# A change to a kernel

A Trainium2 kernel in raw Bass. Each change is traced through the code before it is run; then its result is given, and at the end why.

## The inputs

From the reference program:

~~~python
kernel_name = 'mk_adj_resnorm_d1_adj_r2_8797a3'
_drawn_inputs = setup_inputs
def setup_inputs(seed: int=0):
    np.random.seed(seed)
    _w = jnp.asarray
    def _rec_inputs():
        import jax
        import jax.numpy as jnp
        _gk = jax.random.key(seed)
        x = -0.0002928 + 1 * jax.random.normal(jax.random.fold_in(_gk, 1), (8, 1024, 128), jnp.float32)
        _w = (1.0 + jnp.arange(1024, dtype=jnp.float32)) ** (-0.5)
        _w = _w / _w.mean()
        _pij = jnp.clip(0.0078125 * _w[:, None] * _w[None, :], 0.0, 1.0)
        _a = jax.random.uniform(jax.random.fold_in(_gk, 2), (8, 1024, 1024)) < _pij
        _af = _a.astype(jnp.float32)
        adj = _af
        _nm = jnp.ones((8, 1024), dtype=bool)
        nodemask = jnp.where(_nm, 1.0, 0.0).astype(jnp.float32)
        return (x, adj, nodemask)
    x, adj, nodemask = _rec_inputs()
    def _L0_gnn_setup():
        import jax, jax.numpy as jnp
        import numpy as np
        B, N, C, L = (32, 512, 128, 4)
        def _gru_cell(m, h, w_ih, w_hh, b_ih, b_hh):
            gx = m @ w_ih.T + b_ih
            gh = h @ w_hh.T + b_hh
            xr, xz, xn = jnp.split(gx, 3, axis=-1)
            hr, hz, hn = jnp.split(gh, 3, axis=-1)
            r = jax.nn.sigmoid(xr + hr)
            z = jax.nn.sigmoid(xz + hz)
            n = jnp.tanh(xn + r * hn)
            return (1.0 - z) * n + z * h
        key = jax.random.key(seed)
        ks = jax.random.split(key, 8)
        x = jax.random.normal(ks[0], (B, N, C), dtype=jnp.float32)
        adj = jax.random.randint(ks[1], (B, N, N), 0, 2).astype(jnp.float32)
        mask = jnp.ones((B, N), dtype=jnp.float32)
        s = 1.0 / np.sqrt(C)
        weight = jax.random.uniform(ks[2], (L, C, C), minval=-s, maxval=s, dtype=jnp.float32)
        w_ih = jax.random.uniform(ks[3], (L, 3 * C, C), minval=-s, maxval=s, dtype=jnp.float32)
        w_hh = jax.random.uniform(ks[4], (L, 3 * C, C), minval=-s, maxval=s, dtype=jnp.float32)
        b_ih = jax.random.uniform(ks[5], (L, 3 * C), minval=-s, maxval=s, dtype=jnp.float32)
        b_hh = jax.random.uniform(ks[6], (L, 3 * C), minval=-s, maxval=s, dtype=jnp.float32)
        return {'x': x, 'adj': adj, 'mask': mask, 'weight': weight, 'w_ih': w_ih, 'w_hh': w_hh, 'b_ih': b_ih, 'b_hh': b_hh}
    _L0_gnn_all = _L0_gnn_setup()
    _L0_gnn_in = {k: v for k, v in _L0_gnn_all.items() if k in ('weight', 'w_ih', 'w_hh', 'b_ih', 'b_hh')}
    del _L0_gnn_all
    return {'x': x, 'adj': adj, 'nodemask': nodemask, 'L0_gnn_weight': _L0_gnn_in['weight'], 'L0_gnn_w_ih': _L0_gnn_in['w_ih'], 'L0_gnn_w_hh': _L0_gnn_in['w_hh'], 'L0_gnn_b_ih': _L0_gnn_in['b_ih'], 'L0_gnn_b_hh': _L0_gnn_in['b_hh']}
def setup_inputs(seed=0):
    import zlib
    import numpy as np
    out = dict(_drawn_inputs(seed))
    spreads = {}
    factors = {}
    for name, (base, spread) in spreads.items():
        noise = np.random.default_rng([zlib.crc32(name.encode()), seed]).standard_normal(out[name].shape)
        drawn = base * np.exp(spread * noise) if base else spread * noise
        out[name] = jnp.asarray(drawn.astype(out[name].dtype))
    for name, factor in factors.items():
        out[name] = (out[name] * factor).astype(out[name].dtype)
    return out
~~~

## The kernel

This version passes the check below. Parts that the changes do not touch are left out, as marked.

~~~python
from contextlib import ExitStack
import concourse.bass as bass
from concourse import mybir
F32 = mybir.dt.float32
F32R = mybir.dt.float32r
I32 = mybir.dt.int32
U16 = mybir.dt.uint16
BF16 = mybir.dt.bfloat16
ALU = mybir.AluOpType
ACT = mybir.ActivationFunctionType
AX = mybir.AxisListType
P = 128
EPS = 1e-5
def gnn_kernel(nc, x, adj, nodemask, weight, w_ih, w_hh, b_ih, b_hh, out):
    B, N, C = x.shape
    L = weight.shape[0]
    NB = N // P
    H = N // 2
    HB = NB // 2
    G = 3
    PAIRS = B // 2
    STEPS = 2 * L
    HS = 2 * STEPS
    HS_IN = HS - 4
    ctx = ExitStack()
    with ctx:
        def sb(name, shape, dt=F32):
            return ctx.enter_context(nc.sbuf_tensor(name, shape, dt))
        def sem(name):
            return ctx.enter_context(nc.semaphore(name))
# ... lines 31 to 35 left out
        nat_lo = sb("nat_lo", [P, 2, NB, C], F32R)
        hT = sb("hT", [P, 2, N])
        hT_hi = sb("hT_hi", [P, 2, N], F32R)
        hT_lo = sb("hT_lo", [P, 2, N], F32R)
        S_hi = sb("S_hi", [P, 2, H], F32R)
        S_lo = sb("S_lo", [P, 2, H], F32R)
        work = sb("work", [P, 4, 2, H])
        r_sb, z_sb, t_sb, n_sb = (work[:, i] for i in range(4))
        wx_hi = sb("wx_hi", [P, L, G * C], F32R)
        wx_lo = sb("wx_lo", [P, L, G * C], F32R)
        wh_hi = sb("wh_hi", [P, L, G * C], F32R)
        wh_lo = sb("wh_lo", [P, L, G * C], F32R)
        ident = sb("ident", [P, P])
        ones = sb("ones", [P, 1])
        act_scratch = sb("act_scratch", [P, 1])
        bias = sb("bias", [P, 2, L * G])
        bsum = sb("bsum", [P, L * G])
        mask = sb("mask", [P, B * NB])
        low = sb("low", [P, N], I32)
        lowf = sb("lowf", [P, 1])
        low_sums = sb("low_sums", [P, B * NB])
        low_words = sb("low_words", [P, N], BF16)
        flag = sb("flag", [P, 1], I32)
        stats = sb("stats", [P, NB, 6])
        mv = sb("mv", [P, 2, NB, 2])
        vare = sb("vare", [P, 2, NB])
        mhalf = sb("mhalf", [P, NB])
        rstd = sb("rstd", [P, 2, NB])
        shift = sb("shift", [P, 2, NB])
        p_S = [ctx.enter_context(nc.psum_tensor(f"p_S{h}", [P, H], F32)) for h in range(2)]
        p_r = ctx.enter_context(nc.psum_tensor("p_r", [P, H], F32))
        p_z = ctx.enter_context(nc.psum_tensor("p_z", [P, H], F32))
        p_hn = ctx.enter_context(nc.psum_tensor("p_hn", [P, H], F32))
        p_xn = ctx.enter_context(nc.psum_tensor("p_xn", [P, H], F32))
        p_tr = [ctx.enter_context(nc.psum_tensor(f"p_tr{h}", [P, HB, P], F32)) for h in range(2)]
        p_start = [(p_r, p_z), (p_hn, p_xn), (p_r, p_z), (p_hn, p_xn)]
        p_rows = p_start[L - 1][1][:, G * C:]
        Q = P // 32
        bounce = nc.dram_tensor("bounce", [2, P, H], F32, kind="Internal").ap()
        turned = work[:, 0]
        back = low[:, :].bitcast(F32).rearrange("p (h q j c) -> p h q j c", h=2, q=Q, j=HB)
        def natural(t, s, h):
            return t[:, s, h * HB:(h + 1) * HB].rearrange("p j (q c) -> p q j c", q=Q)
        def flat(t):
            return t[:, :, :].rearrange("p a b -> p (a b)")
        places_start = [work[:, 0:2].rearrange("p a b c -> p (a b c)")[:, 0:N], hT[:, 1],
                        y[:, 0].rearrange("p a b -> p (a b)"), y[:, 1].rearrange("p a b -> p (a b)")]
        w_nat = [t[:, 0:(1 + 2 * G) * C].rearrange("p (q d) -> p q d", d=C) for t in places_start]
        w_tr = work[:, 2:4].rearrange("p a b c -> p (a b c)")[:, 0:L * (1 + G) * C].rearrange("p (l d) -> p l d", l=L)
        bias_rows, mask_rows = (t[:, N - P:N] for t in places_start[0:2])
        ident_zero = sem("ident_zero")
        ident_made = sem("ident_made")
        rows_in = sem("rows_in")
        w_in = [sem(f"w_in{l}") for l in range(L)]
        start_tr = sem("start_tr")
        start_copied = sem("start_copied")
        start_joined = sem("start_joined")
        start_hi = sem("start_hi")
        start_lo = sem("start_lo")
        rows_out = sem("rows_out")
        adj_loaded = [sem(f"adj_loaded{j}") for j in range(NB)]
        adj_ready = sem("adj_ready")
        adj_checked = sem("adj_checked")
        odd_ready = sem("odd_ready")
        ones_made = sem("ones_made")
        x_loaded = [sem(f"x_loaded{s}") for s in range(2)]
        y_loaded = [sem(f"y_loaded{s}") for s in range(2)]
        out_stored = [sem(f"out_stored{s}") for s in range(2)]
        xnat_hi = sem("xnat_hi")
        xnat_lo = sem("xnat_lo")
        x_tr = sem("x_tr")
        xT_hi = sem("xT_hi")
        xT_done = sem("xT_done")
        xT_whole = sem("xT_whole")
        s_done = sem("s_done")
# ... lines 111 to 164 left out
        CHAIN = 5
# ... lines 166 to 169 left out
        def pairs(eng, body):
            body(0, True, False)
            with eng.Fori(1, PAIRS - 1) as p:
                body(p, False, False)
            body(PAIRS - 1, False, True)
        def general(eng, body, stores=False):
            eng.wait_ge(flag_made, 1)
            inexact = eng.value_load(flag[0:1, 0:1], min_val=0, max_val=1)
            if stores:
                eng.wait_ge(out_stored[0], 16 * PAIRS)
                eng.wait_ge(out_stored[1], 16 * (PAIRS + 2))
            with eng.If(inexact != 0):
                with eng.Fori(0, B) as b:
                    body(b)
                if stores:
                    eng.wait_ge(out_stored[1], 16 * (PAIRS + 2 + B))
        def half(h):
            return slice(h * H, (h + 1) * H)
        def quarter(n):
            return slice(n * H // 2, (n + 1) * H // 2)
        LAST_BLOCKS = (slice(0, HB), slice(HB, HB + HB // 2), slice(HB + HB // 2, NB))
        def wait_adj(eng, graph, j, shared=False):
            if not shared:
                eng.wait_ge(adj_ready, NB * graph + j + 1)
            elif j % 2:
                eng.wait_ge(odd_ready, HB * graph + j // 2 + 1)
            else:
                eng.wait_ge(adj_ready, NB * graph + j + 2)
        def by_gate(t):
            return t.rearrange("c (p q) -> c q p", q=G)
        def by_block(t):
            return t.rearrange("c (q p) -> c q p", q=G)
        def store_last(eng, n):
            eng.wait_ge(y_normed, B - 1 + n)
            eng.dma_start(out_v[B - 1][:, LAST_BLOCKS[n]], y[:, 1, LAST_BLOCKS[n]]).then_inc(out_stored[1], 16)
        block = ctx.enter_context(nc.Block())
        @block.sync
        def _(sp):
            def load_layer(l):
                sp.dma_start(w_nat[l][:, 0], weight[l]).then_inc(w_in[l], 16)
                sp.dma_start(w_nat[l][:, 1:1 + G], w_ih[l].rearrange("(p q) d -> p q d", p=P)).then_inc(w_in[l], 16)
                sp.dma_start(w_nat[l][:, 1 + G:], w_hh[l].rearrange("(p q) d -> p q d", p=P)).then_inc(w_in[l], 16)
            def load_rows():
                sp.dma_start(bias_rows[0:L * G], b_ih.rearrange("l (q p) -> (l q) p", p=P)).then_inc(rows_in, 16)
                sp.dma_start(bias_rows[L * G:2 * L * G], b_hh.rearrange("l (q p) -> (l q) p", p=P)).then_inc(rows_in, 16)
                sp.dma_start(mask_rows[0:B * NB], nodemask.rearrange("b (j p) -> (b j) p", p=P)).then_inc(rows_in, 16)
# ... lines 216 to 226 left out
            def next_adj(p, s, first, last, blocks):
                for j in blocks:
                    if s == 0:
                        sp.wait_ge(adj_checked, NB * (2 * p) + j + 1)
                        if first:
                            wait_adj(sp, 1, j, True)
                    else:
                        wait_adj(sp, 2 * p + 2, j)
                    sp.dma_start(adj_in[:, j], adj_v[0 if last else 2 * p + 2 + s, j]).then_inc(adj_loaded[j], 16)
            def store(p, s):
                sp.wait_ge(y_normed, 2 * p + s + 1)
                sp.dma_start(out_v[2 * p + s], y[:, s]).then_inc(out_stored[s], 16)
            def load_y(p, s, first):
                if not first:
                    sp.wait_ge(out_stored[s], 16 * p)
                sp.dma_start(y[:, s], x_v[2 * p + s]).then_inc(y_loaded[s], 16)
            def send_back(p, g, first):
                for h in range(2):
# ... lines 245 to 253 left out
                    elif g == STEPS - 1:
                        sp.wait_ge(y_added, 4 * p + h + 1)
                    else:
                        sp.wait_ge(nat_split, HS_IN * p + 2 * (g - 1) + h + 1)
                    sp.wait_ge(bounce_out[h], 16 * (STEPS * p + g + 1))
                    sp.dma_start(back[:, h].rearrange("p q j c -> p q (j c)"),
                                 bounce[h].rearrange("(q r) (m f) -> (r m) q f", q=Q, m=Q)).then_inc(bounce_back[h], 16)
            def body(p, first, last):
                for g in range(STEPS):
# ... lines 263 to 268 left out
                    elif g == 4:
                        if first:
                            sp.wait_ge(start_tr, L)
                        else:
                            store(p - 1, 0)
                    elif g == 5:
# ... lines 275 to 279 left out
                    if last:
                        pass
                    elif g == 5:
                        for s in range(2):
                            sp.wait_ge(xnat_lo, 2 * p + s + 1)
                            sp.dma_start(x_in[:, s], x_v[2 * p + 2 + s]).then_inc(x_loaded[s], 16)
                    elif g == STEPS - 2:
                        next_adj(p, 1, first, False, range(0, 2))
                    elif g == STEPS - 1:
                        next_adj(p, 1, first, False, range(2, NB))
            pairs(sp, body)
            sp.wait_ge(y0_normed, 1)
            sp.dma_start(out_v[B - 2], y[:, 0]).then_inc(out_stored[0], 16)
            for n in (0, 2):
                store_last(sp, n)
            def graph(b):
                sp.dma_start(adj_in[:, :, :], adj_v[b].rearrange("j p n -> p j n")).then_inc(g_loaded, 16)
                sp.dma_start(x_in[:, 0], x_v[b]).then_inc(g_loaded, 16)
                sp.wait_ge(out_stored[1], 16 * (PAIRS + 2) + 16 * b)
                sp.dma_start(y[:, 0], x_v[b]).then_inc(g_loaded, 16)
                sp.wait_ge(g_normed, b + 1)
                sp.dma_start(out_v[b], y[:, 0]).then_inc(out_stored[1], 16)
            general(sp, graph, stores=True)
        @block.tensor
        def _(pe):
            pe.wait_ge(ident_made, 1)
            def transpose_weights(l):
                px, ph = p_start[l]
                pe.wait_ge(w_in[l], 48)
                if l >= 2:
                    pe.wait_ge(start_lo, l - 1)
                for q in range(G):
                    nc.tensor.transpose(px[:, q * C:(q + 1) * C], w_nat[l][:, 1 + q], ident[:, :])
                nc.tensor.transpose(px[:, G * C:(G + 1) * C], w_nat[l][:, 0], ident[:, :])
                if l == L - 1:
                    pe.wait_ge(rows_in, 48)
                    nc.tensor.transpose(p_rows[:, 0:2 * L * G], bias_rows[0:2 * L * G],
                                        ident[0:2 * L * G, 0:2 * L * G])
                    nc.tensor.transpose(p_rows[:, 2 * L * G:2 * L * G + B * NB], mask_rows[0:B * NB],
                                        ident[0:B * NB, 0:B * NB])
                for q in range(G):
                    last = nc.tensor.transpose(ph[:, q * C:(q + 1) * C], w_nat[l][:, 1 + G + q], ident[:, :])
                last.then_inc(start_tr, 1)
            def join_weights(l):
                pe.wait_ge(start_copied, l + 1)
                nc.tensor.matmul(p_start[l][0][:, 0:G * C], w_tr[:, l, G * C:], w_tr[:, l, 0:G * C],
                                 start=True, stop=True).then_inc(start_joined, 1)
            def transpose_x(p, s, first):
                pe.wait_ge(x_loaded[s], 16 * (p + 1))
                for h in range(2):
                    if not (first and s == 0):
                        pe.wait_ge(xT_done, 4 * p + 2 * s - 2 + h + 1)
                    for i in range(HB):
                        last = nc.tensor.transpose(p_tr[h][:, i, :], x_in[:, s, h * HB + i], ident[:, :])
                    last.then_inc(x_tr, 1)
            transpose_weights(0)
            transpose_x(0, 0, True)
            join_weights(0)
            def transpose_h(p, g, h):
                pe.wait_ge(h_new, HS * p + 2 * g + h + 1)
                for i in range(HB):
                    n0 = h * H + i * P
                    last = nc.tensor.transpose(p_tr[h][:, i, :], hT[:, g % 2, n0:n0 + P], ident[:, :])
                last.then_inc(h_tr, 1)
            def aggregate(p, g, first):
                l, s = divmod(g, 2)
                if first and l == 0:
                    pe.wait_ge(xnat_lo, s + 1)
                    for j in range(NB):
                        wait_adj(pe, s, j, True)
                        for h in range(2):
                            nc.tensor.matmul(p_S[h][:, :], nat_hi[:, s, j], adj_hi[:, s, j, half(h)],
                                             start=(j == 0), stop=False)
                            last = nc.tensor.matmul(p_S[h][:, :], nat_lo[:, s, j], adj_hi[:, s, j, half(h)],
                                                    start=False, stop=(j == NB - 1))
                            if j == NB - 1:
                                last.then_inc(s_done, 1)
                        if s == 0 and 1 <= j < NB - 1:
                            l_next = (j + 1) // 2
                            if j % 2:
                                transpose_weights(l_next)
                            else:
                                join_weights(l_next)
                    return
                if l == 0:
                    pe.wait_ge(xnat_lo, 2 * p + s + 1)
                for n in range(2):
                    for h in range(2):
                        aggregate_part(p, g, h, n)
# ... lines 369 to 378 left out
                                                stop=(j == NB - 1 and part is nat_lo))
                if n == 1:
                    last.then_inc(s_done, 1)
            def product_high(bank, w, l, q, v, start):
                w_h, w_l = w
                cols = slice(q * C, (q + 1) * C)
                nc.tensor.matmul(bank[:, :], w_h[:, l, cols], v[0], start=start, stop=False)
                nc.tensor.matmul(bank[:, :], w_l[:, l, cols], v[0], start=False, stop=False)
            def product_low(bank, w, l, q, v, stop):
                return nc.tensor.matmul(bank[:, :], w[0][:, l, q * C:(q + 1) * C], v[1], start=False, stop=stop)
            def product(bank, w, l, q, v, start, stop):
                product_high(bank, w, l, q, v, start)
                return product_low(bank, w, l, q, v, stop)
            def gates(p, g, h, first, between=None):
                l, s = divmod(g, 2)
                k = 2 * g + h
                if l == 0:
                    pe.wait_ge(xT_hi, 4 * p + k + 1)
                else:
                    pe.wait_ge(h_hi_made, HS_IN * p + k - 4 + 1)
                state = (hT_hi[:, s, half(h)], hT_lo[:, s, half(h)])
                fed = (S_hi[:, h], S_lo[:, h])
                prior = not (first and k == 0)
                if prior:
                    pe.wait_ge(r_act, HS * p + k)
                product_high(p_r, (wh_hi, wh_lo), l, 0, state, True)
                if l == 0:
                    pe.wait_ge(xT_done, 4 * p + k + 1)
                else:
                    pe.wait_ge(h_split, HS_IN * p + k - 4 + 1)
                product_low(p_r, (wh_hi, wh_lo), l, 0, state, False)
                if prior:
                    pe.wait_ge(z_act, HS * p + k)
                product(p_z, (wh_hi, wh_lo), l, 1, state, True, False)
                if prior:
                    pe.wait_ge(t_mul, HS * p + k)
                product(p_hn, (wh_hi, wh_lo), l, 2, state, True, True).then_inc(hn_done, 1)
                if between is not None:
                    between()
                pe.wait_ge(s_hi_made, HS * p + k + 1)
                product_high(p_r, (wx_hi, wx_lo), l, 0, fed, False)
                pe.wait_ge(s_split, HS * p + k + 1)
                product_low(p_r, (wx_hi, wx_lo), l, 0, fed, True).then_inc(r_done, 1)
                product(p_z, (wx_hi, wx_lo), l, 1, fed, False, True).then_inc(z_done, 1)
                if prior:
                    pe.wait_ge(t_add, HS * p + k)
                product(p_xn, (wx_hi, wx_lo), l, 2, fed, True, True).then_inc(xn_done, 1)
            def low_total():
                pe.wait_ge(low_red, 1)
                nc.tensor.matmul(p_S[0][0:1, 0:1], lowf[:, 0:1], ones[:, 0:1], start=True, stop=True).then_inc(low_sum, 1)
            def transpose_last(p, n):
                pe.wait_ge(h_new, HS * p + 2 * STEPS + n)
                bank = (p_tr[1], p_S[0][:, :].rearrange("p (i c) -> p i c", c=C))[n]
                for i in range(HB // 2):
                    n0 = H + quarter(n).start + i * P
                    last = nc.tensor.transpose(bank[:, i, :], hT[:, 1, n0:n0 + P], ident[:, :])
                last.then_inc(h_tr, 1)
            def last_step(p):
                g = STEPS - 1
                pe.wait_ge(flag_made, 1)
                for n in range(2):
                    aggregate_part(p, g, 0, n)
                gates(p, g, 0, False)
                for n in range(2):
                    aggregate_part(p, g, 1, n)
                gates(p, g, 1, False, lambda: transpose_h(p, g, 0))
                for n in range(2):
                    transpose_last(p, n)
            def body(p, first, last):
                for g in range(STEPS):
                    if last and g == STEPS - 1:
                        last_step(p)
                        break
                    if g < 2 and not (first and g == 0):
                        transpose_x(p, g, first)
                    aggregate(p, g, first)
                    if g == 0 and first:
                        pe.wait_ge(start_lo, L)
                        pe.wait_ge(rows_out, 2)
                    for h in range(2):
                        if last and g == STEPS - 2 and h == 1:
                            low_total()
                        gates(p, g, h, first)
            pairs(pe, body)
            def graph(b):
                pe.wait_ge(g_loaded, 48 * b + 48)
                for h in range(2):
                    for i in range(HB):
                        last = nc.tensor.transpose(p_tr[h][:, i, :], x_in[:, 0, h * HB + i], ident[:, :])
                    last.then_inc(g_xtr, 1)
                for l in range(L):
                    if l:
                        pe.wait_ge(g_nat, (L - 1) * b + l)
                    for h in range(2):
                        for j in range(NB):
                            last = nc.tensor.matmul(p_S[h][:, :], x_in[:, 0, j], adj_in[:, j, half(h)],
                                                    start=(j == 0), stop=(j == NB - 1))
                        last.then_inc(g_s, 1)
                    for h in range(2):
                        m = 2 * L * b + 2 * l + h
                        if l == 0:
                            pe.wait_ge(g_xT, 2 * b + h + 1)
                        if l or h:
                            pe.wait_ge(g_dve, CHAIN * m)
                        pe.wait_ge(g_s_out, m + 1)
                        for bank, q, fed, state in ((p_r, 0, True, True), (p_z, 1, True, True),
                                                    (p_hn, 2, False, True), (p_xn, 2, True, False)):
                            terms = []
                            if fed:
                                terms += [(w, g_S[:, half(h)]) for w in (wx_hi, wx_lo)]
                            if state:
                                terms += [(w, hT[:, 0, half(h)]) for w in (wh_hi, wh_lo)]
                            for n, (w, v) in enumerate(terms):
                                last = nc.tensor.matmul(bank[:, :], w[:, l, q * C:(q + 1) * C].bitcast(F32), v,
                                                        start=(n == 0), stop=(n == len(terms) - 1))
                        last.then_inc(g_gates, 1)
                    pe.wait_ge(g_dve, CHAIN * (2 * L * b + 2 * l + 2))
                    for j in range(NB):
                        last = nc.tensor.transpose(p_tr[j // HB][:, j % HB, :], hT[:, 0, j * P:(j + 1) * P], ident[:, :])
                    last.then_inc(g_tr, 1)
            general(pe, graph)
        @block.scalar
        def _(act):
            def copy(dst, src):
                return nc.scalar.activation(dst, src, ACT.Copy)
            act.wait_ge(sums_zero, 1)
            act.wait_ge(ones_made, 1)
            nc.scalar.activation(act_scratch[:, :], ones[:, :], ACT.Sigmoid)
            def split_w_hh(l):
                act.wait_ge(start_tr, l + 1)
                if l == L - 1:
                    act.wait_ge(rows_out, 1)
                copy(by_gate(wh_hi[:, l]), by_block(p_start[l][1][:, 0:G * C]))
            def split_joined(l):
                act.wait_ge(start_joined, l + 1)
                copy(by_gate(wx_hi[:, l]), by_block(p_start[l][0][:, 0:G * C])).then_inc(start_hi, 1)
            def take_adj(p, s, j, first=False):
                act.wait_ge(adj_loaded[j], 16 * (2 * p + s + 1))
                copy(adj_hi[:, s, j], adj_in[:, j]).then_inc(adj_ready, 2 if first else 1)
            def check_adj(p, s, j, first, wrapped):
                act.wait_ge(adj_loaded[j], 16 * (2 * p + s + 1))
                if not (first and s == 1 and j == 0):
                    act.wait_ge(adj_checked, NB * (2 * p + s - 1) + j)
                column = j if wrapped else NB * (2 * p + s) + j
                nc.scalar.activation(low_words[:, :], adj_in[:, j].bitcast(U16)[:, ::2], ACT.Copy,
                                     accum_out=low_sums[:, bass.ds(column, 1)]).then_inc(adj_checked, 1)
            def split_x(p, s, first):
                act.wait_ge(x_loaded[s], 16 * (p + 1))
                if not first:
                    act.wait_ge(s_done, HS * (p - 1) + 2 * (STEPS - 2 + s) + 2)
                copy(nat_hi[:, s], x_in[:, s]).then_inc(xnat_hi, 1)
            def take_xT(p, s):
                for h in range(2):
                    act.wait_ge(x_tr, 4 * p + 2 * s + h + 1)
                    copy(hT_hi[:, s, half(h)], flat(p_tr[h])).then_inc(xT_hi, 1)
            def take_back(p, g, h):
                act.wait_ge(bounce_back[h], 16 * (STEPS * p + g + 1))
                copy(natural(nat_hi, g % 2, h), back[:, h]).then_inc(nat_hi_made, 1)
            def free_turned(p, g, h, first):
                if not (first and g == 0):
                    act.wait_ge(bounce_out[h], 16 * (STEPS * p + g))
            def gate(dst, bank, done, made, func, b, p, k):
                act.wait_ge(done, HS * p + k + 1)
                nc.scalar.activation(dst, bank, func, bias=b).then_inc(made, 1)
            def s_high(p, g, h):
                act.wait_ge(s_done, HS * p + 2 * g + h + 1)
                copy(S_hi[:, h], p_S[h][:, :]).then_inc(s_hi_made, 1)
            def h_high(p, g, h):
                act.wait_ge(h_new, HS * p + 2 * g + h + 1)
                copy(hT_hi[:, g % 2, half(h)], hT[:, g % 2, half(h)]).then_inc(h_hi_made, 1)
            def scale_blocks(s, blocks):
                for j in blocks:
                    last = nc.scalar.activation(y[:, s, j], y[:, s, j], ACT.Identity, bias=shift[:, s, j:j + 1],
                                                scale=rstd[:, s, j:j + 1])
                return last
            def normalise(p, s, blocks):
                act.wait_ge(shift_made, 2 * p + s + 1)
                last = scale_blocks(s, blocks)
                if blocks.stop == NB:
                    last.then_inc(y_normed, 1)
            def normalise_former(blocks):
                last = scale_blocks(0, blocks)
                if blocks.stop == NB:
                    last.then_inc(y0_normed, 1)
            def last_step(p):
# ... lines 564 to 573 left out
                k += 1
                act.wait_ge(shift_made, B - 1)
                normalise_former(range(0, NB // 4))
                free_turned(p, g, 1, False)
                act.wait_ge(r_done, HS * p + k + 1)
                for n in range(2):
                    nc.scalar.activation(r_sb[:, 1, quarter(n)], p_r[:, quarter(n)], ACT.Sigmoid,
                                         bias=b_r).then_inc(r_act, 1)
                gate(z_sb[:, 1], p_z[:, :], z_done, z_act, ACT.Sigmoid, b_z, p, k)
                for n in range(2):
                    act.wait_ge(t_add, HS * p + k + 1 + n)
                    nc.scalar.activation(n_sb[:, 1, quarter(n)], t_sb[:, 1, quarter(n)], ACT.Tanh,
                                         bias=b_n).then_inc(n_act, 1)
            def body(p, first, last):
                checks = [(p, 1, j, first, False) for j in range(NB)]
                checks += [(p + 1, 0, j, False, last) for j in range(NB)]
                for g in range(STEPS):
# ... lines 591 to 595 left out
                    if g == 0:
                        graph_of = (p, 1)
                        places = ((0,), (2,), (4,), (6,)) if first else ((4, 5), (6,), (7,), ())
                    elif g == STEPS - 2 and not last:
                        graph_of = (p + 1, 0)
                        places = ((), (0,), (1, 2), (3, 4, 5))
                    elif g == STEPS - 1 and not last:
                        graph_of = (p + 1, 0)
                        places = ((6,), (7,), (), ())
                    def fill(n):
                        for j in places[n]:
                            take_adj(*graph_of, j, first and g == 0)
                        if g and checks:
                            check_adj(*checks.pop(0))
                        if g in (3, 4) and not first:
                            blocks = (range(0, 2), range(0), range(2, 5), range(5, NB))[n]
                            if len(blocks):
                                normalise(p - 1, g - 3, blocks)
                    early = first and g == 0
                    if l == 0 and not early:
                        take_xT(p, s)
                    s_high(p, g, 0)
                    if not early:
                        fill(0)
                    if 1 <= g <= STEPS - 2:
                        h_high(p, g - 1, 1)
                    if early:
                        s_high(p, g, 1)
                    if g == 0:
                        split_x(p, 1, first)
                    elif g == STEPS - 1 and not last:
                        split_x(p + 1, 0, False)
                    if early:
                        fill(0)
                    else:
                        s_high(p, g, 1)
                    for h in range(2):
                        k = 2 * g + h
                        free_turned(p, g, h, first)
                        gate(r_sb[:, h], p_r[:, :], r_done, r_act, ACT.Sigmoid, bsum[:, G * l:G * l + 1], p, k)
                        gate(z_sb[:, h], p_z[:, :], z_done, z_act, ACT.Sigmoid, bsum[:, G * l + 1:G * l + 2], p, k)
                        if h == 0 and 1 <= g <= STEPS - 2:
                            take_back(p, g - 1, 0)
                        if early:
                            fill(1 + h)
                        elif h == 1:
                            fill(1)
                        gate(n_sb[:, h], t_sb[:, h], t_add, n_act, ACT.Tanh, bias[:, 0, G * l + 2:G * l + 3], p, k)
                        if h == 0:
                            if 1 <= g <= STEPS - 2:
                                take_back(p, g - 1, 1)
                    if early:
                        fill(3)
                    if l < L - 1:
                        h_high(p, g, 0)
                    if not early:
                        fill(2)
                        fill(3)
                    if g == STEPS - 1 and not last:
                        for j in range(0, 4):
                            take_adj(p + 1, 1, j)
            split_x(0, 0, True)
            split_w_hh(0)
            take_adj(0, 0, 0, True)
            take_xT(0, 0)
            split_joined(0)
            for l in range(1, L):
                take_adj(0, 0, 2 * l, True)
                split_w_hh(l)
                split_joined(l)
            act.wait_ge(rows_out, 2)
            pairs(act, body)
            normalise_former(range(NB // 4, NB))
            store_last(act, 1)
            def graph(b):
                for h in range(2):
                    act.wait_ge(g_xtr, 2 * b + h + 1)
                    copy(hT[:, 0, half(h)], flat(p_tr[h])).then_inc(g_xT, 1)
                for l in range(L):
                    for h in range(2):
                        act.wait_ge(g_s, 2 * L * b + 2 * l + h + 1)
                        copy(g_S[:, half(h)], p_S[h][:, :]).then_inc(g_s_out, 1)
                    for h in range(2):
                        m = 2 * L * b + 2 * l + h
                        act.wait_ge(g_gates, m + 1)
                        nc.scalar.activation(r_sb[:, 0], p_r[:, :], ACT.Sigmoid, bias=bsum[:, G * l:G * l + 1])
                        nc.scalar.activation(z_sb[:, 0], p_z[:, :], ACT.Sigmoid,
                                             bias=bsum[:, G * l + 1:G * l + 2]).then_inc(g_rz, 1)
                        act.wait_ge(g_dve, CHAIN * m + 2)
                        nc.scalar.activation(n_sb[:, 0], t_sb[:, 0], ACT.Tanh,
                                             bias=bias[:, 0, G * l + 2:G * l + 3]).then_inc(g_n, 1)
            general(act, graph)
        @block.vector
        def _(dve):
            def lo(dst, src, hi):
                return nc.vector.tensor_tensor(dst, src, hi.bitcast(F32), ALU.subtract)
            nc.vector.memset(ones[:, :], 1.0).then_inc(ones_made, 1)
            nc.vector.memset(low_sums[:, :], 0.0).then_inc(sums_zero, 1)
            def copy_weights(l):
                dve.wait_ge(start_tr, l + 1)
                nc.vector.tensor_copy(w_tr[:, l], p_start[l][0][:, 0:(1 + G) * C]).then_inc(start_copied, 1)
            def split_weights(l):
                dve.wait_ge(start_hi, l + 1)
                lo(by_gate(wh_lo[:, l]), by_block(p_start[l][1][:, 0:G * C]), by_gate(wh_hi[:, l]))
                lo(by_gate(wx_lo[:, l]), by_block(p_start[l][0][:, 0:G * C]), by_gate(wx_hi[:, l])).then_inc(start_lo, 1)
            def split_x(p, s):
                dve.wait_ge(xnat_hi, 2 * p + s + 1)
                lo(nat_lo[:, s], x_in[:, s], nat_hi[:, s]).then_inc(xnat_lo, 1)
            def take_xT(p, s):
                for h in range(2):
                    dve.wait_ge(xT_hi, 4 * p + 2 * s + h + 1)
                    lo(hT_lo[:, s, half(h)], flat(p_tr[h]), hT_hi[:, s, half(h)]).then_inc(xT_done, 1)
            def take_odd(s, j):
                dve.wait_ge(adj_loaded[j], 16 * (s + 1))
                nc.vector.tensor_copy(adj_hi[:, s, j], adj_in[:, j]).then_inc(odd_ready, 1)
            def take_rows():
                nc.vector.tensor_copy(bias[:, :, :].rearrange("p a b -> p (a b)"), p_rows[:, 0:2 * L * G])
                nc.vector.tensor_copy(mask[:, :], p_rows[:, 2 * L * G:2 * L * G + B * NB]).then_inc(rows_out, 1)
            def turn(p, g, h):
                dve.wait_ge(h_new, HS * p + 2 * g + h + 1)
                nc.vector.transpose(turned[:, h].rearrange("p (m j c) -> p m j c", m=Q, j=HB),
                                    hT[:, g % 2, half(h)].rearrange("p (j r m) -> p m j r", j=HB, m=Q)).then_inc(h_turned, 1)
            def take_back(p, g, h):
                dve.wait_ge(nat_hi_made, HS_IN * p + 2 * g + h + 1)
                lo(natural(nat_lo, g % 2, h), back[:, h], natural(nat_hi, g % 2, h)).then_inc(nat_split, 1)
            def residual(p, s, h):
                if h == 0:
                    dve.wait_ge(y_loaded[s], 16 * (p + 1))
                dve.wait_ge(bounce_back[h], 16 * (STEPS * p + STEPS - 2 + s + 1))
                for i in range(HB):
                    j = h * HB + i
                    col = NB * (2 * p + s) + j
                    after = y[:, s, j].rearrange("p (q c) -> p q c", q=Q)
                    last = nc.vector.scalar_tensor_tensor(after, back[:, h, :, i], mask[:, bass.ds(col, 1)], after,
                                                          ALU.mult, ALU.add)
                last.then_inc(y_added, 1)
            def measure(p, s, h):
                dve.wait_ge(y_added, 4 * p + 2 * s + h + 1)
                for i in range(HB):
                    j = h * HB + i
                    last = nc.vector.bn_stats(stats[:, j], y[:, s, j])
                last.then_inc(y_stats, 1)
            def wait_stats(p, s, h):
                dve.wait_ge(y_stats, 4 * p + 2 * s + h + 1)
            def moments(s, h):
                for j in range(h * HB, (h + 1) * HB):
                    last = nc.vector.bn_aggr(mv[:, s, j], stats[:, j])
                if h == 1:
                    last.then_inc(y_aggr, 1)
            def variance_eps(p, s):
                dve.wait_ge(y_aggr, 2 * p + s + 1)
                nc.vector.tensor_scalar(vare[:, s], mv[:, s, :, 1], EPS, None, ALU.add).then_inc(var_eps, 1)
            def graph_moments(p, s):
                for h in range(2):
                    moments(s, h)
                variance_eps(p, s)
            def make_shift(p, s):
                dve.wait_ge(rstd_made, 2 * p + s + 1)
                nc.vector.scalar_tensor_tensor(shift[:, s], mv[:, s, :, 0], -1.0, rstd[:, s], ALU.mult,
                                               ALU.mult).then_inc(shift_made, 1)
            def s_low(p, g, h):
                dve.wait_ge(s_hi_made, HS * p + 2 * g + h + 1)
                lo(S_lo[:, h], p_S[h][:, :], S_hi[:, h]).then_inc(s_split, 1)
            def new_state(p, g, h):
                dve.wait_ge(d_mul, HS * p + 2 * g + h + 1)
                nc.vector.tensor_tensor(hT[:, g % 2, half(h)], n_sb[:, h], t_sb[:, h], ALU.add).then_inc(h_new, 1)
            def h_low(p, g, h):
                dve.wait_ge(h_hi_made, HS_IN * p + 2 * g + h + 1)
                lo(hT_lo[:, g % 2, half(h)], hT[:, g % 2, half(h)], hT_hi[:, g % 2, half(h)]).then_inc(h_split, 1)
            def mask_low():
                dve.wait_ge(adj_checked, B * NB)
                nc.vector.tensor_reduce(lowf[:, :], low_sums[:, :], AX.X, ALU.max).then_inc(low_red, 1)
            def gated(p, k, h, cols, n=0):
                dve.wait_ge(hn_done, HS * p + k + 1)
                dve.wait_ge(r_act, HS * p + k + 1 + n)
                nc.vector.scalar_tensor_tensor(t_sb[:, h, cols], p_hn[:, cols], bias[:, 1, G * L - 1:G * L],
                                               r_sb[:, h, cols], ALU.add, ALU.mult).then_inc(t_mul, 1)
            def candidate(p, k, h, cols, n=0):
                dve.wait_ge(xn_done, HS * p + k + 1)
                dve.wait_ge(t_mul, HS * p + k + 1 + n)
                nc.vector.tensor_tensor(t_sb[:, h, cols], p_xn[:, cols], t_sb[:, h, cols], ALU.add).then_inc(t_add, 1)
            def last_normalise(n):
                dve.wait_ge(rstd_made, B + n)
                for j in range(LAST_BLOCKS[n].start, LAST_BLOCKS[n].stop):
                    last = nc.vector.tensor_scalar(y[:, 1, j], y[:, 1, j], mv[:, 1, j, 0:1], rstd[:, 1, j:j + 1],
                                                   ALU.subtract, ALU.mult)
                last.then_inc(y_normed, 1)
            def last_variance(p, n):
                blocks = LAST_BLOCKS[n]
                dve.wait_ge(y_stats, 4 * p + 2 + n + 1)
                for j in range(blocks.start, blocks.stop):
                    last = nc.vector.bn_aggr(mv[:, 1, j], stats[:, j])
                last.then_inc(y_aggr, 1)
                dve.wait_ge(y_aggr, 2 * p + 1 + n + 1)
                nc.vector.tensor_scalar(vare[:, 1, blocks], mv[:, 1, blocks, 1], EPS, None, ALU.add).then_inc(var_eps, 1)
            def last_half_residual(p):
                dve.wait_ge(y_loaded[1], 16 * (p + 1))
                dve.wait_ge(h_tr, 1)
                for j in range(HB):
                    last = nc.vector.scalar_tensor_tensor(y[:, 1, j], p_tr[0][:, j, :], mask[:, (B - 1) * NB + j:(B - 1) * NB + j + 1],
                                                          y[:, 1, j], ALU.mult, ALU.add)
                last.then_inc(y_added, 1)
            def last_residual(p, n):
                bank = (p_tr[1], p_S[0][:, :].rearrange("p (i c) -> p i c", c=C))[n]
                dve.wait_ge(h_tr, 2 + n)
                for i in range(HB // 2):
                    j = LAST_BLOCKS[1 + n].start + i
                    last = nc.vector.scalar_tensor_tensor(y[:, 1, j], bank[:, i, :], mask[:, (B - 1) * NB + j:(B - 1) * NB + j + 1],
                                                          y[:, 1, j], ALU.mult, ALU.add)
                last.then_inc(y_added, 1)
            def last_measure(p, n):
                dve.wait_ge(y_added, 4 * p + 3 + n + 1)
                for j in range(LAST_BLOCKS[1 + n].start, LAST_BLOCKS[1 + n].stop):
                    last = nc.vector.bn_stats(stats[:, j], y[:, 1, j])
                last.then_inc(y_stats, 1)
# ... lines 811 to 860 left out
            def body(p, first, last):
                for g in range(STEPS):
                    l, s = divmod(g, 2)
                    if last and g == STEPS - 1:
                        last_step(p)
                        break
                    ended = (p, 0) if g == STEPS - 1 else (p - 1, 1) if g == 0 and not first else None
                    if g:
                        new_state(p, g - 1, 1)
# ... lines 870 to 893 left out
                    for h in range(2):
# ... lines 895 to 905 left out
                            take_back(p, g - 1, h)
                        if h == 0:
                            if g == 2 and not first:
                                measure(p - 1, 1, 0)
                            if g in (2, 3) and not first:
                                make_shift(p - 1, g - 2)
                            if last and g == STEPS - 2:
                                dve.wait_ge(low_sum, 1)
                                nc.vector.tensor_scalar(flag[0:1, :], p_S[0][0:1, 0:1], 0.0, None,
                                                        ALU.is_gt).then_inc(flag_made, 1)
                            if first and g == 0:
                                take_odd(1, 1)
                                take_odd(1, 3)
                    if first and g == 0:
                        take_odd(1, 5)
                    new_state(p, g, 0)
                    turn(p, g, 0)
                    if 1 <= g <= 2 and not first:
                        wait_stats(p - 1, g - 1, 1)
                    if l < L - 1:
                        h_low(p, g, 0)
                    if ended:
                        residual(*ended, 1)
                    if first and g == 0:
                        take_odd(1, 7)
                    if 1 <= g <= 2 and not first:
                        graph_moments(p - 1, g - 1)
                    if last and g == STEPS // 2 + 1:
                        mask_low()
            split_x(0, 0)
            copy_weights(0)
            take_odd(0, 1)
            take_xT(0, 0)
            split_weights(0)
            for l in range(1, L):
                copy_weights(l)
                if l == L - 1:
                    take_rows()
                take_odd(0, 2 * l + 1)
                split_weights(l)
            dve.wait_ge(rows_out, 1)
            nc.vector.tensor_tensor(bsum[:, :], bias[:, 0], bias[:, 1], ALU.add).then_inc(rows_out, 1)
            pairs(dve, body)
            def graph(b):
                for l in range(L):
                    for h in range(2):
                        m = 2 * L * b + 2 * l + h
                        n, t, z = n_sb[:, 0], t_sb[:, 0], z_sb[:, 0]
                        dve.wait_ge(g_rz, m + 1)
                        nc.vector.scalar_tensor_tensor(t, p_hn[:, :], bias[:, 1, G * l + 2:G * l + 3],
                                                       r_sb[:, 0], ALU.add, ALU.mult).then_inc(g_dve, 1)
                        dve.wait_ge(g_dve, CHAIN * m + 1)
                        nc.vector.tensor_tensor(t, p_xn[:, :], t, ALU.add).then_inc(g_dve, 1)
                        dve.wait_ge(g_n, m + 1)
                        nc.vector.tensor_tensor(t, hT[:, 0, half(h)], n, ALU.subtract).then_inc(g_dve, 1)
                        dve.wait_ge(g_dve, CHAIN * m + 3)
                        nc.vector.tensor_tensor(t, z, t, ALU.mult).then_inc(g_dve, 1)
                        dve.wait_ge(g_dve, CHAIN * m + 4)
                        nc.vector.tensor_tensor(hT[:, 0, half(h)], n, t, ALU.add).then_inc(g_dve, 1)
                    dve.wait_ge(g_tr, L * b + l + 1)
                    for h in range(2):
                        if l < L - 1:
                            last = nc.vector.tensor_copy(x_in[:, 0, h * HB:(h + 1) * HB], p_tr[h][:, :, :])
                        if l == L - 1:
                            for i in range(HB):
                                j = h * HB + i
                                last = nc.vector.scalar_tensor_tensor(
                                    y[:, 0, j], p_tr[h][:, i, :], mask[:, bass.ds(NB * b + j, 1)], y[:, 0, j],
                                    ALU.mult, ALU.add)
                    last.then_inc(g_nat if l < L - 1 else g_added, 1)
                dve.wait_ge(g_added, b + 1)
                for j in range(NB):
                    last = nc.vector.bn_stats(stats[:, j], y[:, 0, j])
                last.then_inc(g_stats, 1)
                dve.wait_ge(ident_made, 1)
# ... lines 981 to 993 left out
        def _(pool):
# ... lines 995 to 999 left out
            def inverse_deviation(p, s):
                pool.wait_ge(var_eps, 2 * p + s + 1)
                nc.gpsimd.tensor_tensor(rstd[:, s], vare[:, s], mhalf[:, :], ALU.pow).then_inc(rstd_made, 1)
            def body(p, first, last):
                for g in range(STEPS):
                    l, s = divmod(g, 2)
                    if l == 0:
                        for h in range(2):
                            pool.wait_ge(xT_done, 4 * p + 2 * s + h + 1)
                            nc.gpsimd.tensor_tensor(hT[:, s, half(h)], hT_hi[:, s, half(h)].bitcast(F32),
                                                    hT_lo[:, s, half(h)].bitcast(F32), ALU.add).then_inc(xT_whole, 1)
                    for h in range(1 if last and g == STEPS - 1 else 2):
                        k = 2 * g + h
                        if l == 0:
# ... lines 1014 to 1035 left out
            def graph(b):
                pool.wait_ge(g_var, b + 1)
                nc.gpsimd.tensor_tensor(rstd[:, 0], vare[:, 0], mhalf[:, :], ALU.pow).then_inc(g_rstd, 1)
            general(pool, graph)
_INS = ['x', 'adj', 'nodemask', 'L0_gnn_weight', 'L0_gnn_w_ih', 'L0_gnn_w_hh', 'L0_gnn_b_ih', 'L0_gnn_b_hh']
def kernel(**inputs):
# ... lines 1042 to 1047 left out
    for name in _INS:
        a = _np.ascontiguousarray(inputs[name])
        arrays[f"in_{name}_dram"] = a
        args.append(nc.dram_tensor(f"in_{name}_dram", a.shape, _mybir.dt.from_np(a.dtype), kind="ExternalInput").ap())
    out = nc.dram_tensor("out_0_dram", inputs["x"].shape, _mybir.dt.float32, kind="ExternalOutput").ap()
# ... lines 1053 to 1056 left out
~~~

## The check

Each version is built for the chip and then run in the instruction-level simulator with its race detector on. The run must end, and the outputs must be finite and agree with the reference within bounds. A version can fail by a data race, a semaphore race, a deadlock, NaN or inf, wrong values, a read of memory that it has not written, or a refusal by the build. The simulator fills memory that was never written with NaN and refuses most reads of bytes that still belong to an earlier tile.

## Change 1, to the kernel above

~~~diff
--- before.py
+++ after.py
@@ -412,6 +412,9 @@
                 product(p_z, (wh_hi, wh_lo), l, 1, state, True, False)
                 if prior:
                     pe.wait_ge(t_mul, HS * p + k)
+                else:
+                    pe.wait_ge(start_lo, L)
+                    pe.wait_ge(rows_out, 1)
                 product(p_hn, (wh_hi, wh_lo), l, 2, state, True, True).then_inc(hn_done, 1)
                 if between is not None:
                     between()
@@ -453,8 +456,7 @@
                         transpose_x(p, g, first)
                     aggregate(p, g, first)
                     if g == 0 and first:
-                        pe.wait_ge(start_lo, L)
-                        pe.wait_ge(rows_out, 2)
+                        pe.wait_ge(start_lo, L - 1)
                     for h in range(2):
                         if last and g == STEPS - 2 and h == 1:
                             low_total()
@@ -506,8 +508,6 @@
             nc.scalar.activation(act_scratch[:, :], ones[:, :], ACT.Sigmoid)
             def split_w_hh(l):
                 act.wait_ge(start_tr, l + 1)
-                if l == L - 1:
-                    act.wait_ge(rows_out, 1)
                 copy(by_gate(wh_hi[:, l]), by_block(p_start[l][1][:, 0:G * C]))
             def split_joined(l):
                 act.wait_ge(start_joined, l + 1)
@@ -629,6 +629,8 @@
                         fill(0)
                     else:
                         s_high(p, g, 1)
+                    if early:
+                        act.wait_ge(rows_out, 2)
                     for h in range(2):
                         k = 2 * g + h
                         free_turned(p, g, h, first)
@@ -663,7 +665,6 @@
                 take_adj(0, 0, 2 * l, True)
                 split_w_hh(l)
                 split_joined(l)
-            act.wait_ge(rows_out, 2)
             pairs(act, body)
             normalise_former(range(NB // 4, NB))
             store_last(act, 1)
@@ -939,9 +940,9 @@
             split_weights(0)
             for l in range(1, L):
                 copy_weights(l)
+                take_odd(0, 2 * l + 1)
                 if l == L - 1:
                     take_rows()
-                take_odd(0, 2 * l + 1)
                 split_weights(l)
             dve.wait_ge(rows_out, 1)
             nc.vector.tensor_tensor(bsum[:, :], bias[:, 0], bias[:, 1], ALU.add).then_inc(rows_out, 1)
~~~

### Trace

1. The hunks in order.
- PE `gates`: for k = 0 of the first pair, waits `start_lo >= L` and `rows_out >= 1` now stand before the `p_hn` product.
- PE `body`: the wait before the first gates becomes `start_lo >= L - 1`; its `rows_out >= 2` goes.
- ACT `split_w_hh`: `rows_out >= 1` for l = 3 goes. It guarded a read of `p_start[3][1]`, which is `p_xn`.
- ACT `body`: `rows_out >= 2` appears before the early gate loop, and the same wait before `pairs` goes.
- DVE start: `take_odd(0, 7)` now precedes `take_rows`.

2. Can PE overwrite start data in `p_r` or `p_z`? `p_start` gives layers 0 and 2 to `(p_r, p_z)` and layers 1 and 3 to `(p_hn, p_xn)`. The value `start_lo = 3` arrives with the last read of `split_weights(2)`, which waited for `start_hi >= 3`; ACT's two copies of layer 2 stand before that increment on its FIFO queue. Both banks are therefore drained when `product_high(p_r, ...)` starts. The layer 0 weights it reads were finished earlier still.

3. Can PE overwrite `p_hn` or `p_xn` early? At k = 0 `prior` is false, so the new branch waits for `start_lo >= 4` and `rows_out >= 1`. The first covers `split_weights(3)` on both banks, and the second covers `take_rows`. The `p_xn` product comes later in the same queue. That closes both banks against PE.

4. Does ACT read `bsum` or `bias` before they exist? The first reader is `gate(r_sb[:, 0], ...)`. The early wait `rows_out >= 2` stands directly before that loop, and DVE gives the second increment on the `bsum` add. Before it ACT runs `s_high`, `split_x` and `fill(0)`, none of which takes a bias. Both increments come from DVE, the second after its own wait for 1, so no different increments can satisfy a wait.

5. Does the new order form a cycle? DVE in trip l = 3 waits for `start_tr` 4, copies, waits for `adj_loaded[7] >= 16`, runs `take_rows`, and waits for `start_hi` 4. PE gives `start_tr` 4 in trip j = 5, and `join_weights(3)` in trip j = 6 needs only `start_copied` 4, which precedes `take_odd`. Trip j = 7 needs `odd_ready >= 4`, from `take_odd(0, 7)`. ACT needs `start_joined` 4 for its last increment. The initial adjacency loads are among omitted lines; the printed waits show no cycle.

6. Are the aliases in `work` safe? `r_sb` covers `w_nat[0]` and `bias_rows`; `t_sb` and `n_sb` cover `w_tr`. ACT writes `r_sb` after `r_done`, and DVE writes `t_sb` after `hn_done`; both are later PE increments than the start transposes and joins. MATMULs finish in program order by the Trainium skill's TensorE page, so these writes are ordered.

7. What did the removed ACT wait order? For l = 3 ACT now runs `copy(by_gate(wh_hi[:, l]), by_block(p_start[l][1][:, 0:G * C]))` after `start_tr >= 4`. It reads `p_xn` columns 0 to 383. DVE, also after `start_tr >= 4`, copies `p_hn`, runs `take_odd(0, 7)`, then reads `p_rows`, which is `p_xn[:, 384:]`. A `[P, H]` fp32 tensor with H = 512 is 2048 bytes, one whole bank, so the columns are disjoint but the bank and all four quadrants are shared.

8. Does another edge order those reads? Before `take_rows`, DVE's most recent waits are on `start_tr`, `adj_loaded[7]` and, from the previous trip, `start_hi` 3. None follows ACT's l = 3 copy. In the other direction ACT waits for `start_tr` 4 and before that for `adj_loaded[6]`; neither follows `take_rows`. `start_hi` 4 comes from ACT after the copy, but DVE waits for it only inside `split_weights(3)`, behind `take_rows`. The moved `take_odd` adds delay, not an edge: late data for `adj_loaded[6]` can hold ACT back until DVE reaches `take_rows`.

9. Does a pair of reads matter? The Trainium skill's PSUM page says ScalarE and VectorE accesses to one bank and quadrant collide even when both read disjoint columns, and that hardware does not arbitrate. The pair is thus a real bank conflict, although the data has no write hazard.

10. Weighing: the riskiest PE accesses close through `start_lo` and `rows_out`, and the late bias wait closes. The unordered ACT and DVE reads of `p_xn` remain. A checker based on ordering is expected to report them; one sensitive only to actual overlap may let them through, since `take_odd` separates them in time. The forecast is a PSUM bank conflict during the start phase.

Verdict before the run: it fails with a data race (chance of passing: 25 in 100).

### Result

The version failed with a data race.

~~~text
PsumBankConflict: PSUM bank conflict (core 0): DVE READ(p_xn) and the earlier Activation READ(p_xn) both use PSUM bank 5, partitions 0-31, and nothing orders them: the earlier instruction is Activation instruction #15 and engine DVE is only synchronized with Activation instructions through #13.
Prior Instruction I-3511 : ACT Activation wait:S[start_tr]>=4 out=[dt.float32r@wh_hi_set+1152:[[1536, 128], [1, 3], [3, 128]]] in=[dt.float32@p_xn_set:[[512, 128], [1, 384]], 0, 1, 0] func=ActivationFunctionType.Copy 
Current Instruction I-4818 : DVE TensorCopy out=[dt.float32@bias_set:[[24, 128], [1, 24]]] in=[dt.float32@p_xn_set+384:[[512, 128], [1, 24]]] 
~~~

## Trying a fix

Steps 7 and 8 found it: I-3511 is ACT's l = 3 `wh_hi` copy from `p_xn`, and I-4818 is the `bias` copy in `take_rows`, both in bank 5. `take_rows` must follow `start_hi >= 4`; moving it behind `split_weights(3)` supplies that edge without restoring ACT's wait.

~~~diff
--- before.py
+++ after.py
@@ -942,7 +942,7 @@
                 copy_weights(l)
                 take_odd(0, 2 * l + 1)
+                split_weights(l)
                 if l == L - 1:
                     take_rows()
-                split_weights(l)
             dve.wait_ge(rows_out, 1)
             nc.vector.tensor_tensor(bsum[:, :], bias[:, 0], bias[:, 1], ALU.add).then_inc(rows_out, 1)
~~~

ACT increments `start_hi` to 4 after its `p_xn` copy, and `split_weights(3)` waits for it, so both `take_rows` reads are ordered. ACT reaches that increment without `rows_out`, so no printed cycle appears. PE still waits for `start_lo >= L` and `rows_out >= 1` before `p_hn`, and ACT for 2 before any bias. Counts and space stay the same. The remaining risk is a second fault hidden behind the first, chiefly from the relaxed PE waits or an omitted line. Chance of passing: 88 in 100.

The patched version passed the check.

The run confirms that ordering `take_rows` behind `start_hi` 4 removes the fault and that the start still ends; it was not run on a chip. The patch cures the fault. It gives up `take_rows` running before the two subtractions of `split_weights(3)`. "`take_rows` must follow `start_hi >= 4`" is too strong: the reverse order, with ACT waiting for `rows_out` 1 in `split_w_hh(3)`, would order the reads too.

## Why change 1 failed

The rule is the PSUM page's: two engines that access one bank and quadrant at the same time collide, read against read and disjoint columns included. Before the change, the `act.wait_ge(rows_out, 1)` in `split_w_hh` had put the DVE reads first.

A chip could be harmed: when the reads coincide, the page gives status 1004 and mostly wrong read data. Whether they coincide in a given execution was not tested.

The trace in hindsight. The forecast was right. Steps 7 and 8 decided it: the same bank with disjoint columns, then no ordering edge in either direction. Step 10 left open whether the checker goes by ordering or by actual overlap; the message settles that, objecting because "nothing orders them". Step 5 named its omitted initial loads, and the verdict did not rest on them. The failing run did not settle its freedom from deadlock. The patched version ended, with `take_odd(0, 7)` still ahead of `take_rows` but `split_weights(3)` now between them.

To carry over. When a wait between two engines is removed, check every PSUM bank and quadrant that both still read or write, even in disjoint columns. It is enough that one engine waits, before its own access, for an increment that the other gives with its access or on a later compute instruction.
